# A change to a kernel

A Trainium2 kernel in raw Bass. Each change is traced through the code before it is run; then its result is given, and at the end why.

## The inputs

From the reference program:

~~~python
kernel_name = 'mk_adaln_attn_ffn_d1_seqx_r4_30e63d'
~~~

The reference program's inputs, by name, type and shape:

~~~text
x: float32 [64, 64, 256]
cond_8: float32 [64, 8]
L0_cond_W_base: float32 [256, 256]
L0_cond_b_base: float32 [256]
L0_cond_As: float32 [8, 16, 256]
L0_cond_Bs: float32 [8, 256, 16]
L0_attn_q_w: float32 [256, 256]
L0_attn_k_w: float32 [256, 256]
L0_attn_v_w: float32 [256, 256]
L0_attn_o_w: float32 [256, 256]
L0_attn_cs_w1: float32 [64, 256]
L0_attn_cs_b1: float32 [64]
L0_attn_cs_w2: float32 [16, 64]
L0_attn_cs_b2: float32 [16]
L0_attn_decay_params: float32 [16, 16]
L0_cond2_weight: float32 [8, 256, 256]
L0_cond2_mask: float32 [256, 256]
L0_cond2_bias: float32 [256]
L0_ffn_ln1_g: float32 [256]
L0_ffn_ln1_b: float32 [256]
L0_ffn_ln2_g: float32 [256]
L0_ffn_ln2_b: float32 [256]
L0_ffn_Wq: float32 [256, 256]
L0_ffn_Wk: float32 [256, 256]
L0_ffn_Wv: float32 [256, 256]
L0_ffn_Wo: float32 [256, 256]
L0_ffn_Wg: float32 [256, 8]
L0_ffn_W1: float32 [8, 256, 1024]
L0_ffn_b1: float32 [8, 1024]
L0_ffn_W2: float32 [8, 1024, 256]
L0_ffn_b2: float32 [8, 256]
~~~

## The kernel

This version passes the check below. Parts that the changes do not touch are left out, as marked.

~~~python
import concourse.bass as bass
from concourse import mybir
from contextlib import ExitStack
F32 = mybir.dt.float32
F16 = mybir.dt.float16
U32 = mybir.dt.uint32
I32 = mybir.dt.int32
ALU = mybir.AluOpType
ACT = mybir.ActivationFunctionType
AX_X = mybir.AxisListType.X
P = 128
B, T, D = 64, 64, 256
H, DH = 16, 16
E, R = 8, 16
# ... lines 15 to 17 left out
GB = 4
GT = GB * T
NG = B // GB
NT = GT // P
NR = 4
NTOK = B * T
K = 2
REGION = NTOK + P
NROWS = E * REGION + P
# ... lines 27 to 30 left out
G_AT = 2 * D
ID_AT = G_AT + 2 * E
ROW = ID_AT + 2
WE = 2 * D * F // P
W2_AT = WE // 2
# ... lines 36 to 42 left out
def bass_adaln_attn_ffn(nc, x_t, cond_t, w_base, b_base, lora_a, lora_b, wq, wk, wv, wo, cs_w1, cs_b1, cs_w2,
                        cs_b2, decay, c2_w, c2_mask, c2_bias, ln1_g, ln1_b, ln2_g, ln2_b, fq, fk, fv, fo, fg,
                        fw, fb1, fb2, ident_in, pad_ids, out):
    with ExitStack() as ctx:
# ... lines 47 to 50 left out
        bank = [ctx.enter_context(nc.psum_tensor(f"bank{i}", [P, 512], F32)) for i in range(8)]
# ... lines 52 to 70 left out
        xs = nc.dram_tensor("rows_by_expert", [NROWS, ROW // 2], I32, kind="Internal").ap()
# ... lines 72 to 97 left out
        zeros = sb("zeros", [P, D])
        scale_w = sb("scale_w", [P, 2])
# ... lines 100 to 129 left out
        hn = sb("hn", [P, NT, D])
# ... lines 131 to 141 left out
        lg = sb("lg", [P, NT, E])
# ... lines 143 to 149 left out
        m_tm = sb("m_tm", [P, NT, D])
        acc = sb("acc", [P, NT, D])
        stage = sb("stage", [P, W2_AT])
        halves = sb("halves", [P, 2, W2_AT], F16)
        rows = sb("rows", [P, NT, ROW], F16)
        ln2_rows = sb("ln2_rows", [P, 2, D])
        lower = sb("lower", [P, P])
        ones = sb("ones", [P, P])
        picked = sb("picked", [P, NT, E])
        rank = sb("rank", [P, NT, E])
        tot = sb("tot", [P, NT, E])
        before = sb("before", [P, NT + 1, E])
# ... lines 162 to 166 left out
        pad_row = sb("pad_row", [P, ROW], F16)
        pad_pos = sb("pad_pos", [P, E], U32)
        alone_pos = sb("alone_pos", [P, 1], U32)
# ... lines 170 to 189 left out
        ones_h = sb("ones_h", [1, P], F16)
        id_h = sb("id_h", [P, P], F16)
        srows = sb("srows", [P, UNROLL, ROW], F16)
        sxt = sb("sxt", [P, 2, 2 * CH, P], F16)
# ... lines 194 to 214 stand in the diff
        block = ctx.enter_context(nc.Block())
        loads = [
            (w_base_s, w_base), (lora_a_s, lora_a), (lora_b_s, lora_b), (wq_s, wq), (wk_s, wk), (wv_s, wv),
            (wo_s, wo), (fq_s, fq), (fk_s, fk), (fv_s, fv), (fo_s, fo), (cs_w1_s, cs_w1), (cs_w2_s, cs_w2),
# ... lines 219 to 221 left out
        def _(sp):
            for n in names:
                if n not in software:
                    sp.sem_inc(s[n], START)
            for dst, src in loads:
                sp.dma_start(dst[:], src).then_inc(s["weights_in"], 16)
            for j, src in enumerate((ln1_g, ln1_b)):
                sp.dma_start(lng[:, j, :], src).then_inc(s["weights_in"], 16)
            sp.dma_start(c2_bias_s[:], c2_bias.partition_broadcast(P)).then_inc(s["weights_in"], 16)
            sp.dma_start(cond_all[:], cond_t.partition_broadcast(P)).then_inc(s["weights_in"], 16)
            for e in range(E):
                sp.dma_start(cond_er[e * R:(e + 1) * R, :], cond_t[e, :].partition_broadcast(R)).then_inc(s["weights_in"], 16)
            for j in range(2):
                sp.dma_start(ln2_rows[:, j, :], (ln2_g, ln2_b)[j].partition_broadcast(P)).then_inc(s["weights_in"], 16)
            sp.wait_ge(s["consts_made"], START + CONSTS)
            sp.dma_start(out[NTOK:NTOK + P, :], zeros[:, :]).then_inc(s["zero_rows"], 16)
            sp.dma_start(pad_row[:, ID_AT:ID_AT + 2].bitcast(I32), pad_ids).then_inc(s["zero_rows"], 16)
            sp.dma_start(xt[:, :, :], x_t[:, :, 0:GT]).then_inc(s["xt_in"], 16)
            def weights_in(i):
                sp.wait_ge(s["split_made"], START + i)
                sp.dma_start(stage[:, :], fw[:, bass.ds(i, 1), :].rearrange("p e w -> p (e w)")).then_inc(s["stage_in"], 16)
            def halves_out(i):
# ... lines 244 to 254 stand in the diff
            sp.wait_ge(s["acc_out"], START + NG * 16)
            sp.wait_ge(s["scattered"], 16 + NG * K * NT * 16)
            sp.wait_ge(s["lg_made"], START + NG)
            sp.wait_ge(s["gate_ready"], START + NG)
            sp.wait_ge(s["rows_made"], START + NG)
            sp.wait_ge(s["zero_rows"], START + 32)
            sp.wait_ge(s["xt_in"], START + NG * 16)
            for e in range(E):
                sp.dma_start(w_all[:, e, :, :, :], w_split[:, 2 * e:2 * e + 2, :, :]).then_inc(s[f"w_in{e}"], 16)
                if e == 0:
                    sp.wait_ge(s["pads_out"], E * 16)
                    sp.wait_ge(s["tables_made"], START + 2)
            def load(i, k):
                j = i * UNROLL + k
                row = sp.value_load(tile_row_i[0:1, bass.ds(j, 1)], min_val=0, max_val=E * REGION)
                sp.dma_start(srows[:, k, :].bitcast(I32), xs[bass.ds(row, P), :]).then_inc(s[f"srows_in{k}"], 16)
            for k in range(UNROLL):
                load(0, k)
            with sp.Fori(1, NI) as i:
                for k in range(UNROLL):
                    sp.wait_ge(s["added"], 16 + (i * UNROLL + (k - UNROLL + 1)) * 16)
# ... lines 276 to 282 left out
        def _(pool):
# ... lines 284 to 289 left out
            nc.gpsimd.memset(zeros[:], 0.0).then_inc(s["consts_made"], 1)
            nc.gpsimd.memset(pad_row[:], 0.0).then_inc(s["consts_made"], 1)
            nc.gpsimd.memset(ones_h[:], 1.0).then_inc(s["consts_made"], 1)
            nc.gpsimd.iota(pid_u[:], [[0, 1]], base=0, channel_multiplier=1).then_inc(s["consts_made"], 1)
            nc.gpsimd.iota(tile_ku[:], [[1, NJT]], base=0, channel_multiplier=0).then_inc(s["consts_made"], 1)
            nc.gpsimd.memset(v_pair[:], 0.0).then_inc(s["consts_made"], 1)
            nc.gpsimd.memset(v_decay[:], 0.0).then_inc(s["consts_made"], 1)
            nc.gpsimd.memset(q_decay[:], 0.0).then_inc(s["consts_made"], 1)
            nc.gpsimd.memset(q_block[:], 0.0).then_inc(s["consts_made"], 1)
            nc.gpsimd.memset(k_block[:], 0.0).then_inc(s["consts_made"], 1)
            nc.gpsimd.memset(lam_first[:], 0.0).then_inc(s["consts_made"], 1)
            nc.gpsimd.iota(iota8u[:], [[1, E]], base=0, channel_multiplier=0).then_inc(s["consts_made"], 1)
            pool.wait_ge(s["consts_made"], START + 18)
            nc.gpsimd.affine_select(out=lower[:, :], in_=lower[:, :], compare_op=ALU.is_gt, fill=0.0,
                                    base=0, pattern=[[1, P]], channel_multiplier=-1).then_inc(s["consts_made"], 1)
            pool.wait_ge(s["consts_made"], START + 19)
            for half in range(2):
                rows_ = slice(half * T, half * T + T)
                nc.gpsimd.affine_select(out=causal[rows_, :], in_=causal[rows_, :], compare_op=ALU.is_ge, fill=0.0,
                                        base=0, pattern=[[1, T]], channel_multiplier=-1).then_inc(s["consts_made"], 1)
                pool.wait_ge(s["consts_made"], START + 20 + half)
# ... lines 311 to 321 stand in the diff
            def first_norm(i):
# ... lines 323 to 334 stand in the diff
                    pool.wait_ge(s["max_kept"], START + i * GB + b + 1)
                    if b >= 2:
                        pool.wait_ge(s["st_ready"], START + i * GB + b - 1)
                    G.tensor_tensor(shift[:, b % 2, :, :], row_max[:, b, :].unsqueeze(2).to_broadcast([P, CH * NR, T]),
                                    diag_ones[:, :].unsqueeze(1).to_broadcast([P, CH * NR, T]), ALU.mult).then_inc(s["shift_made"], 1)
            def second_norm(i):
# ... lines 341 to 353 stand in the diff
                tick(i)
                for t in range(NT):
# ... lines 356 to 381 stand in the diff
                G.indirect_dma_start(out=xs[:, :], out_offset=bass.IndirectOffsetOnAxis(ap=pad_pos[:, e:e + 1], axis=0),
                                     in_=pad_row[:, :].bitcast(I32), in_offset=None).then_inc(s["pads_out"], 16)
            with pool.Fori(0, NI) as i:
                for k in range(UNROLL):
                    j = i * UNROLL + k
                    pool.wait_ge(s["added"], 16 + j * 16)
                    pool.wait_ge(s["ye_kept"], START + j + 1)
                    tick(NG + j)
                    G.indirect_dma_start(out=out[:, :], out_offset=bass.IndirectOffsetOnAxis(ap=srows[:, k, ID_AT:ID_AT + 2].bitcast(U32), axis=0),
                                         in_=ys[:, k % 2, :], in_offset=None, compute_op=ALU.add).then_inc(s["added"], 16)
        @block.tensor
        def _(pe):
            def mm(o, l, r, first, last):
                return nc.tensor.matmul(o, l, r, start=first, stop=last, skip_group_check=True)
            def wait(name, v):
                pe.wait_ge(s[name], START + v)
            wait("weights_in", W_IN)
            wait("consts_made", CONSTS)
            wait("derived", 1)
            wait("mask_done", 6)
# ... lines 402 to 406 left out
            def project_tokens(o, w, x):
                for t in range(NT):
                    for c in range(CH):
                        last = mm(o[:, t * D:(t + 1) * D], x[:, c, t * P:(t + 1) * P], w[:, c, :], c == 0, c == CH - 1)
                return last
            def to_features(o, x):
                for c in range(CH):
# ... lines 414 to 425 stand in the diff
                        mm(bank[1][:, o * GT:(o + 1) * GT], w_base_s[:, c, o * P:(o + 1) * P], xt[:, c, :], o == 0 and c == 0, False)
            def conditioned_lora(i):
                wait("lora_kept", i + 1)
                for o in range(CH):
                    last = mm(bank[1][:, o * GT:(o + 1) * GT], lora_b_s[:, o * P:(o + 1) * P], lora_h[:, :], False, True)
                last.then_inc(s["y0_ready"], 1)
            def decay_first(i):
                wait("y0_kept", i + 1)
                wait("x1t_kept", i)
# ... lines 435 to 441 stand in the diff
                for c in range(CH):
                    last = mm(bank[0][:, c * GT:(c + 1) * GT], cs_w2_s[:, c * P:(c + 1) * P], cs_h[0:DC, :], True, True)
                last.then_inc(s["cs2_ready"], 1)
                project(bank[1], wk_s, y0t).then_inc(s["k_ready"], 1)
                project(bank[2], wq_s, y0t).then_inc(s["q_ready"], 1)
            def decayed_scores(i, sequences):
                for b in sequences:
                    if b == 0:
                        wait("lc_kept", i + 1)
                        wait("v_kept", i + 1)
                        wait("k_kept", i + 1)
                        wait("q_kept", i + 1)
                    if b >= 2:
                        wait("s_kept", i * GB + b - 1)
                    for c in range(CH):
                        last = mm(bank[3 * (b % 2)][:, c * NR * T:(c + 1) * NR * T],
                                  k_decay[:, c, b, :, :].rearrange("p a t -> p (a t)"),
                                  q_decay[:, c, b, :, :].rearrange("p r t -> p (r t)"), True, True)
                    last.then_inc(s["s_ready"], 1)
# ... lines 461 to 468 left out
            def output_projection(i):
                wait("y_kept", i + 1)
                project(bank[2], wo_s, yt).then_inc(s["o_ready"], 1)
            def x1_to_tokens(i):
                wait("x1t_kept", i + 1)
                wait("mt_kept", i)
                for t in range(NT):
                    for c in range(CH):
                        last = nc.tensor.transpose(bank[5][:, t * D + c * P:t * D + (c + 1) * P], x1t[:, c, t * P:(t + 1) * P], ident[:, :])
                last.then_inc(s["x1_ready"], 1)
            def mixed(i, g):
                if g == 0:
                    wait("z2_kept", i)
                wait("xg_made", i * E + g + 1)
                for t in range(NT):
                    for c in range(CH):
                        last = mm(bank[4][:, t * D:(t + 1) * D], xg[:, g % 2, c, t * P:(t + 1) * P], c2_w_s[:, c, g, :],
                                  g == 0 and t == 0 and c == 0, g == E - 1 and c == CH - 1)
                last.then_inc(s["z_ready"] if g == E - 1 else s["xg_used"], 1)
            def first_norm(i):
                wait("x1_kept", i + 1)
                wait("hn_made", i * (2 * NT) + NT)
# ... lines 491 to 497 stand in the diff
                wait("z_kept", i + 1)
                project_tokens(bank[4], fv_s, ht).then_inc(s["vb_ready"], 1)
            def by_query(i, b):
# ... lines 501 to 537 left out
            def context_projection(i):
                wait("ctxt_kept", i + 1)
                project_tokens(bank[4], fo_s, ctx_t).then_inc(s["wo_ready"], 1)
            def second_norm(i):
                wait("m_made", i + 1)
                to_features(bank[5], m_tm).then_inc(s["mt_ready"], 1)
            def gating(i):
                wait("mt_kept", i + 1)
                for t in range(NT):
                    for c in range(CH):
                        last = mm(bank[6][:, t * E:(t + 1) * E], ht[:, c, t * P:(t + 1) * P], fg_s[:, c, :], c == 0, c == CH - 1)
                last.then_inc(s["gate_ready"], 1)
# ... lines 550 to 603 stand in the diff
            decay_second(0)
            decayed_scores(0, range(GB))
            attended(0)
            output_projection(0)
            groups(1, finish=False)
# ... lines 609 to 614 stand in the diff
            wait("ranks_kept", NG)
            wait("mt_kept", NG)
            wait("tables_made", 3)
# ... lines 618 to 667 left out
        def _(act):
            def wait(name, v):
                act.wait_ge(s[name], START + v)
# ... lines 671 to 735 left out
            def keep_second_norm(i):
                wait("mt_ready", i + 1)
                nc.scalar.copy(ht[:, :, :], bank[5][:, :].rearrange("p (c t) -> p c t", c=CH)).then_inc(s["mt_kept"], 1)
            def router(i):
                wait("lg_made", i + 1)
                A(ex[:, :, :], lg[:, :, :], ACT.Exp).then_inc(s["ex_made"], 1)
            def put_out(i):
                wait("acc_made", i + 1)
                act.dma_start(out[bass.ds(i * GT, GT), :].rearrange("(n p) d -> p n d", p=P), acc[:, :, :]).then_inc(s["acc_out"], 16)
            def groups(i, finish=True, begin=True):
# ... lines 746 to 759 stand in the diff
                keep_queries(h)
                keep_softmax_values(h)
                if begin:
# ... lines 763 to 768 stand in the diff
            keep_decay_values(0)
            keep_decay_second(0)
            keep_y(0)
            groups(1, finish=False)
            with act.Fori(2, NG) as i:
# ... lines 774 to 779 left out
            wait("split_made", NG)
            wait("split_out", NG * 16)
            def hidden(i, first):
                for k in range(UNROLL):
                    e = act.value_load(tile_e_i[0:1, bass.ds(i * UNROLL + k, 1)], min_val=0, max_val=E - 1)
                    for hf in range(2):
# ... lines 786 to 788 left out
                        for f in range(4):
                            last = A(hid[:, k % 2, hf * 4 + f, :], bank[2 * (k % 2) + hf][:, f * P:(f + 1) * P], ACT.Gelu_apprx_tanh,
                                     scale=1.0 / W_SCALE, bias=b1_all[:, bass.ds(e, 1), hf * 4 + f])
                        last.then_inc(s["h_kept"], 1)
            hidden(0, True)
            with act.Fori(1, NI) as i:
                hidden(i, False)
# ... lines 796 to 802 stand in the diff
                steps[name] += 1
                ins.then_inc(s[name], 1)
                dve.wait_ge(s[name], base + (START + steps[name]))
            def step(ins):
                then(ins, "setup_steps")
# ... lines 808 to 810 left out
            wait("consts_made", CONSTS)
            wait("weights_in", W_IN)
# ... lines 813 to 834 left out
                V.tensor_copy(diag_ones[rows_, :], ident[rows_, rows_]).then_inc(s["mask_done"], 1)
            V.tensor_reduce(par_mask[:, 0:1], ident[:, :].rearrange("p (q a f) -> p q a f", a=2, f=DH)[:, :, 0, :], mybir.AxisListType.XY, ALU.add).then_inc(s["mask_done"], 1)
            V.tensor_reduce(par_mask[:, 1:2], ident[:, :].rearrange("p (q a f) -> p q a f", a=2, f=DH)[:, :, 1, :], mybir.AxisListType.XY, ALU.add).then_inc(s["mask_done"], 1)
            V.tensor_scalar(half_b2[:], cs_b2_s[:], 0.5, None, ALU.mult).then_inc(s["mask_done"], 1)
# ... lines 839 to 843 left out
            V.tensor_scalar(base_01[:, :], base_t[:, :], 0.1, None, ALU.mult).then_inc(s["mask_done"], 1)
            wait("mask_done", 6)
            def keep_lora(i):
                wait("lora_ready", i + 1)
                wait("y0_ready", i)
                V.scalar_tensor_tensor(out=lora_h[:, :].rearrange("p (b t) -> p b t", t=T), in0=bank[0][:, 0:GT].rearrange("p (b t) -> p b t", t=T),
                                       scalar=LORA_SCALE, in1=cond_er[:, bass.ds(i * GB, GB)].unsqueeze(2).to_broadcast([P, GB, T]),
                                       op0=ALU.mult, op1=ALU.mult).then_inc(s["lora_kept"], 1)
            def decays(i):
                steps["decay_steps"] = 0
                def step(ins):
                    then(ins, "decay_steps", i * DECAY_STEPS)
                wait("lc_kept", i + 1)
                wait("q_kept", i)
                for c in range(CH):
                    ins = V.tensor_scalar(lam[:, c * GT:(c + 1) * GT], lc[:, c * GT:(c + 1) * GT], base_01[:, c:c + 1], base_11[:, c:c + 1], ALU.mult, ALU.add)
                step(ins)
                step(V.tensor_scalar(lam[:, :], lam[:, :], LAM_MAX, 0.0, ALU.min, ALU.max))
                starts = lam[:, 0:CH * GT:HALF]
                step(V.tensor_copy(lam_first[:, 0:CH * GT:HALF], starts))
                step(V.memset(starts, 0.0))
                step(V.tensor_tensor_scan(cum[:, :], lam[:, :], lam_first[:, :], 0.0, ALU.mult, ALU.add))
                step(V.reciprocal(cum_mid[:, :], cum[:, HALF - 1:CH * GT:T]))
                first = cum[:, :].rearrange("p (n t) -> p n t", t=T)[:, :, 0:HALF]
                step(V.tensor_tensor(first, first, cum_mid[:, :].unsqueeze(2).to_broadcast([P, CH * GB, HALF]), ALU.mult))
            def inverse_decays(i):
                then(V.reciprocal(cum_inv[:, :], cum[:, :]), "decay_steps", i * DECAY_STEPS)
                assert steps["decay_steps"] == DECAY_STEPS
            def keep_decayed(i):
                wait("k_ready", i + 1)
                wait("s_ready", i * GB)
                for par in range(2):
                    ins = V.scalar_tensor_tensor(out=k_decay[:, :, :, par, :].rearrange("p c b t -> p (c b) t"),
# ... lines 877 to 882 stand in the diff
                    ins = V.tensor_tensor(q_decay[q, :, :, r, :].rearrange("p c b t -> p (c b) t"), bank[2][q, :].rearrange("p (n t) -> p n t", t=T),
                                          cum[q, :].rearrange("p (n t) -> p n t", t=T), ALU.mult)
                ins.then_inc(s["q_kept"], 1)
            def keep_scores(i, b):
                wait("s_ready", i * GB + b + 1)
                wait("y_ready", i)
                V.tensor_tensor(s_decay[:, b, :, :, :].rearrange("p c r t -> p (c r) t"),
                                bank[3 * (b % 2)][:, :].rearrange("p (n t) -> p n t", t=T),
                                causal[:, :].unsqueeze(1).to_broadcast([P, CH * NR, T]), ALU.mult).then_inc(s["s_kept"], 1)
            def keep_x1t(i):
# ... lines 893 to 895 left out
                V.tensor_tensor(x1t[:, :, :], bank[2][:, :].rearrange("p (c t) -> p c t", c=CH), xt[:, :, :], ALU.add).then_inc(s["x1t_kept"], 1)
            def mix_operand(i, g):
                if g == 0:
                    wait("x1t_kept", i + 1)
                if g >= 2:
                    wait("xg_used", i * (E - 1) + g - 1)
                else:
                    wait("z_ready", i)
                V.tensor_tensor(xg[:, g % 2, :, :].rearrange("p c (b t) -> p c b t", t=T),
                                x1t[:, :, :].rearrange("p c (b t) -> p c b t", t=T),
                                cond_all[:, g, bass.ds(i * GB, GB)].unsqueeze(1).unsqueeze(3).to_broadcast([P, CH, GB, T]), ALU.mult).then_inc(s["xg_made"], 1)
            def ffn_step(ins, i):
                then(ins, "ffn_steps", i * FFN_STEPS)
            def norm(i, k):
                for t in range(NT):
                    ins = V.bn_stats(stats[:, t, :], z[:, t, :])
                ffn_step(ins, i)
                tick()
                for t in range(NT):
                    ins = V.bn_aggr(mv[:, t, :], stats[:, t, :])
                ffn_step(ins, i)
                V.tensor_scalar(var_e[:, :], mv[:, :, 1], EPS, None, ALU.add).then_inc(s["var_made"], 1)
            def normalise(i, k):
                wait("rstd_made", i * 2 + k + 1)
                wait("ht_ready", i + k)
                for t in range(NT):
                    V.tensor_scalar(hn[:, t, :], z[:, t, :], mv[:, t, 0:1], rstd[:, t:t + 1], ALU.subtract, ALU.mult).then_inc(s["hn_made"], 1)
            def keep_z(i):
                steps["ffn_steps"] = 0
                wait("z_ready", i + 1)
                V.tensor_tensor(z[:, :, :], bank[4][:, :].rearrange("p (t d) -> p t d", t=NT),
# ... lines 927 to 932 stand in the diff
                wait("kb_ready", i + 1)
                wait("st_ready", i * GB)
                src = bank[7][:, :].rearrange("p (n t) -> p n t", t=T)
# ... lines 936 to 938 left out
                for par in range(2):
                    ins = V.tensor_scalar(k_pair[:, :, :, par, :].rearrange("p c b t -> p (c b) t"), src, par_mask[:, par:par + 1], None, ALU.mult)
                ins.then_inc(s["kb_kept"], 1)
# ... lines 942 to 946 left out
            def keep_weighted(i, t):
# ... lines 948 to 951 left out
                V.tensor_tensor(ctxn[:, t, :].rearrange("p (h a f) -> p h a f", a=2, f=DH),
                                pv[:, :, 0:PV].rearrange("p h (a f) -> p h a f", a=2),
                                sum_inv[:, t, :, :].unsqueeze(3).to_broadcast([P, CH * NR, 2, DH]), ALU.mult).then_inc(s["ctx_kept"], 1)
            def keep_z2(i):
                wait("wo_ready", i + 1)
                V.tensor_tensor(z[:, :, :], bank[4][:, :].rearrange("p (t d) -> p t d", t=NT), z[:, :, :], ALU.add).then_inc(s["z2_kept"], 1)
                wait("z2_kept", i + 1)
                norm(i, 1)
            def finish_z2(i):
# ... lines 961 to 972 stand in the diff
                step(ins)
                tick()
                for t in range(NT):
                    ins = V.max_index(top_i[:, t, :], top[:, t, :], lg[:, t, :])
                step(ins)
                V.tensor_copy(top_f[:, :, :], top_i[:, :, :])
                step(V.tensor_tensor(lg[:, :, :], lg[:, :, :], top[:, :, 0:1].to_broadcast([P, NT, E]), ALU.subtract))
                for j in range(2):
                    ins = V.tensor_tensor(pick[:, :, j, :], iota8[:, :].unsqueeze(1).to_broadcast([P, NT, E]),
                                          top_f[:, :, j:j + 1].to_broadcast([P, NT, E]), ALU.is_equal)
                step(ins)
                V.tensor_tensor(picked[:, :, :], pick[:, :, 0, :], pick[:, :, 1, :], ALU.add).then_inc(s["lg_made"], 1)
# ... lines 985 to 991 stand in the diff
                step(V.tensor_tensor(ex[:, :, :], ex[:, :, :], ex_sum[:, :].unsqueeze(2).to_broadcast([P, NT, E]), ALU.mult))
                step(V.tensor_tensor(ex[:, :, :], ex[:, :, :], picked[:, :, :], ALU.mult))
                step(V.tensor_reduce(two_sum[:, :], ex[:, :, :], AX_X, ALU.add))
                step(V.reciprocal(two_sum[:, :], two_sum[:, :]))
                wait("scattered", i * (K * NT * 16))
# ... lines 997 to 1004 stand in the diff
                step(V.tensor_tensor(rank[:, :, :], rank[:, :, :], region0[:, :].unsqueeze(1).to_broadcast([P, NT, E]), ALU.add))
                for k in range(K):
                    ins = V.tensor_tensor(slot[:, k, :, :], pick[:, :, k, :], rank[:, :, :], ALU.mult)
                step(ins)
                step(V.tensor_reduce(pos_f[:, :, :], slot[:, :, :, :], AX_X, ALU.add))
                V.tensor_copy(pos_u[:, :, :], pos_f[:, :, :]).then_inc(s["pos_made"], 1)
# ... lines 1011 to 1043 stand in the diff
                    maxima(h, b)
                if begin:
                    keep_x1t(i)
                    mix_operand(i, 0)
# ... lines 1048 to 1059 stand in the diff
            mix_operand(0, 0)
            mix_operand(0, 1)
            groups(1, finish=False)
            with dve.Fori(2, NG) as i:
                groups(i)
# ... lines 1065 to 1070 stand in the diff
                then(ins, "table_steps")
            count = before[:, 0, :]
            link(V.tensor_tensor(pad_pos_f[:, :], count, region0[:, :], ALU.add))
            link(V.tensor_scalar(pad_pos_f[:, :], pad_pos_f[:, :], pid[:, 0:1], None, ALU.add))
# ... lines 1075 to 1131 left out
def kernel(x, cond_8, L0_cond_W_base, L0_cond_b_base, L0_cond_As, L0_cond_Bs, L0_attn_q_w, L0_attn_k_w, L0_attn_v_w,
# ... lines 1133 to 1138 left out
    def rows(a):
# ... lines 1140 to 1179 left out
~~~

## The check

Each version is built for the chip and then run in the instruction-level simulator with its race detector on. The run must end, and the outputs must be finite and agree with the reference within bounds. A version can fail by a data race, a semaphore race, a deadlock, NaN or inf, wrong values, a read of memory that it has not written, or a refusal by the build. The simulator fills memory that was never written with NaN and refuses most reads of bytes that still belong to an earlier tile.

## Change 1, to the kernel above

~~~diff
--- before.py
+++ after.py
@@ -194,21 +194,21 @@
         hid = stage[:, :].rearrange("p (k f t) -> p k f t", k=2, f=FC)
         hid_s = halves[:, :, :].rearrange("p s w -> p (s w)").rearrange("p (k s f t) -> p k s f t", k=2, s=2, f=FC)
         ys = sb("ys", [P, 2, D])
-        names = ("weights_in xt_in consts_made mask_done derived setup_steps decay_steps ffn_steps table_steps pool_steps ticks "
+        names = ("weights_in xt_in consts_made mask_done derived setup_steps decay_steps ffn_steps route_steps table_steps row_steps split_steps ticks "
                  "lora_ready lora_kept y0_ready y0_kept cs1_ready cs1_kept cs2_ready lc_kept v_ready v_kept "
                  "k_ready k_kept q_ready q_kept s_ready s_kept y_ready y_kept o_ready x1t_kept "
                  "xg_made xg_used x1_ready x1_kept z_ready z_kept var_made rstd_made hn_made ht_ready ht_kept "
                  "qb_ready qb_kept kb_ready kb_kept vb_ready vb_kept smax_ready max_kept shift_made st_ready p_kept "
                  "pv_ready ctx_kept ctxt_ready ctxt_kept wo_ready z2_kept acc_made mt_ready mt_kept gate_ready lg_made "
-                 "ex_made stage_in split_made split_out m_made rows_made ranks_ready ranks_kept pos_made scattered acc_out "
+                 "logits_kept ex_made stage_in split_made split_out m_made rows_made ranks_ready ranks_kept pos_made scattered acc_out "
                  "pads_out tables_made zero_rows t_ready xt_kept h_ready h_kept hid_split hi_made "
                  "ye_ready ye_kept added ").split()
         names += [f"srows_in{k}" for k in range(UNROLL)] + [f"w_in{e}" for e in range(E)]
         s = {n: sem(n) for n in names}
         CONSTS = 21
-        POOL_STEPS = 4
         DECAY_STEPS = 8
-        FFN_STEPS = 25
+        FFN_STEPS = 6
+        ROUTE_STEPS = 18
         START = 1
         software = ("scattered", "added", "pads_out")
         HALF = T // 2
@@ -244,11 +244,16 @@
                 sp.wait_ge(s["split_made"], START + i + 1)
                 sp.dma_start(w_split[:, bass.ds(i, 1), :, :].rearrange("p e s w -> p (e s) w"),
                              halves[:, :, :]).then_inc(s["split_out"], 16)
-            with sp.Fori(1, NG) as i:
-                weights_in(i - 1)
+            def x_in(i):
                 sp.wait_ge(s["x1t_kept"], START + i)
                 sp.dma_start(xt[:, :, :], x_t[:, :, bass.ds(i * GT, GT)]).then_inc(s["xt_in"], 16)
-                halves_out(i - 1)
+            weights_in(0)
+            x_in(1)
+            with sp.Fori(2, NG) as i:
+                x_in(i)
+                halves_out(i - 2)
+                weights_in(i - 1)
+            halves_out(NG - 2)
             weights_in(NG - 1)
             halves_out(NG - 1)
             sp.wait_ge(s["split_out"], START + NG * 16)
@@ -311,11 +316,9 @@
             pool.wait_ge(s["consts_made"], START + CONSTS)
             pool.wait_ge(s["mask_done"], START + 6)
             G = nc.gpsimd
-            steps = [0]
-            def step(ins, i):
-                steps[0] += 1
-                ins.then_inc(s["pool_steps"], 1)
-                pool.wait_ge(s["pool_steps"], i * POOL_STEPS + (START + steps[0]))
+            def then(ins, name, i, k):
+                ins.then_inc(s[name], 1)
+                pool.wait_ge(s[name], i * 2 + (START + k))
             def tick(n):
                 pool.wait_ge(s["ticks"], START + n)
                 G.tensor_tensor(pool_tick[:, 0:1], pool_tick[:, 1:2], pool_tick[:, 1:2], ALU.mult).then_inc(s["ticks"], 1)
@@ -323,12 +326,11 @@
                 pool.wait_ge(s["var_made"], START + i * 2 + 1)
                 G.tensor_tensor(rstd[:], var_e[:], expo[:], ALU.pow).then_inc(s["rstd_made"], 1)
             def scale_weights(i):
-                steps[0] = 0
                 pool.wait_ge(s["stage_in"], START + i * 16 + 16)
-                step(G.tensor_tensor(stage[:, :], stage[:, :], scale_w[:, 0:1].to_broadcast([P, W2_AT]), ALU.mult), i)
+                then(G.tensor_tensor(stage[:, :], stage[:, :], scale_w[:, 0:1].to_broadcast([P, W2_AT]), ALU.mult), "split_steps", i, 1)
             def split_weights(i):
                 pool.wait_ge(s["split_out"], START + i * 16)
-                step(G.tensor_tensor(halves[:, 0, :], stage[:, :], scale_w[:, 1:2].to_broadcast([P, W2_AT]), ALU.add), i)
+                then(G.tensor_tensor(halves[:, 0, :], stage[:, :], scale_w[:, 1:2].to_broadcast([P, W2_AT]), ALU.add), "split_steps", i, 2)
                 G.tensor_tensor(halves[:, 1, :], stage[:, :], halves[:, 0, :], ALU.subtract).then_inc(s["split_made"], 1)
             def shifts(i):
                 for b in range(GB):
@@ -341,13 +343,14 @@
                 pool.wait_ge(s["var_made"], START + i * 2 + 2)
                 G.tensor_tensor(rstd[:], var_e[:], expo[:], ALU.pow).then_inc(s["rstd_made"], 1)
                 pool.wait_ge(s["hn_made"], START + i * (2 * NT) + 2 * NT)
-                step(G.tensor_tensor(m_tm[:, :, :], hn[:, :, :], ln2_rows[:, 0, :].unsqueeze(1).to_broadcast([P, NT, D]), ALU.mult), i)
+                then(G.tensor_tensor(m_tm[:, :, :], hn[:, :, :], ln2_rows[:, 0, :].unsqueeze(1).to_broadcast([P, NT, D]), ALU.mult), "row_steps", i, 1)
                 G.tensor_tensor(m_tm[:, :, :], m_tm[:, :, :], ln2_rows[:, 1, :].unsqueeze(1).to_broadcast([P, NT, D]), ALU.add).then_inc(s["m_made"], 1)
+            def expert_rows(i, first=False):
                 pool.wait_ge(s["m_made"], START + i + 1)
-                pool.wait_ge(s["scattered"], 16 + i * (K * NT * 16))
-                step(G.tensor_tensor(rows[:, :, 0:D], m_tm[:, :, :], scale_w[:, 1:2].unsqueeze(2).to_broadcast([P, NT, D]), ALU.add), i)
+                if not first:
+                    pool.wait_ge(s["scattered"], 16 + i * (K * NT * 16))
+                then(G.tensor_tensor(rows[:, :, 0:D], m_tm[:, :, :], scale_w[:, 1:2].unsqueeze(2).to_broadcast([P, NT, D]), ALU.add), "row_steps", i, 2)
                 G.tensor_tensor(rows[:, :, D:2 * D], m_tm[:, :, :], rows[:, :, 0:D], ALU.subtract).then_inc(s["rows_made"], 1)
-                assert steps[0] == POOL_STEPS, steps[0]
             def scatter(i):
                 pool.wait_ge(s["rows_made"], START + i + 1)
                 pool.wait_ge(s["pos_made"], START + i + 1)
@@ -356,26 +359,24 @@
                     for k in range(K):
                         G.indirect_dma_start(out=xs[:, :], out_offset=bass.IndirectOffsetOnAxis(ap=pos_u[:, k, t:t + 1], axis=0),
                                              in_=rows[:, t, :].bitcast(I32), in_offset=None).then_inc(s["scattered"], 16)
-            def groups(h, finish=True):
-                g = h - 1
+            def groups(h, finish=True, send=True):
                 if finish:
-                    second_norm(g)
+                    second_norm(h - 1)
+                if send:
+                    scatter(h - 2)
                 scale_weights(h)
                 first_norm(h)
                 if finish:
-                    scatter(g)
+                    expert_rows(h - 1, first=not send)
                 shifts(h)
                 split_weights(h)
-            pool.wait_ge(s["zero_rows"], START + 32)
-            pool.wait_ge(s["mask_done"], START + 6)
-            G.indirect_dma_start(out=xs[:, :], out_offset=bass.IndirectOffsetOnAxis(ap=alone_pos[:, :], axis=0),
-                                 in_=pad_row[:, :].bitcast(I32), in_offset=None).then_inc(s["scattered"], 16)
-            G.indirect_dma_start(out=out[:, :], out_offset=bass.IndirectOffsetOnAxis(ap=pad_row[:, ID_AT:ID_AT + 2].bitcast(U32), axis=0),
-                                 in_=zeros[:, :], in_offset=None, compute_op=ALU.add).then_inc(s["added"], 16)
-            groups(0, finish=False)
-            with pool.Fori(1, NG) as h:
+            groups(0, finish=False, send=False)
+            groups(1, send=False)
+            with pool.Fori(2, NG) as h:
                 groups(h)
             second_norm(NG - 1)
+            scatter(NG - 2)
+            expert_rows(NG - 1)
             scatter(NG - 1)
             pool.wait_ge(s["tables_made"], START + 1)
             for e in range(E):
@@ -414,12 +415,13 @@
                     for t in range(NT):
                         last = nc.tensor.transpose(o[:, c * GT + t * P:c * GT + (t + 1) * P], x[:, t, c * P:(c + 1) * P], ident[:, :])
                 return last
-            def conditioned(i):
+            def lora(i):
                 wait("xt_in", i * 16 + 16)
                 wait("s_kept", i * GB)
                 for c in range(CH):
                     last = mm(bank[0][:, 0:GT], lora_a_s[:, c, :], xt[:, c, :], c == 0, c == CH - 1)
                 last.then_inc(s["lora_ready"], 1)
+            def conditioned(i):
                 wait("y_kept", i)
                 for o in range(CH):
                     for c in range(CH):
@@ -435,7 +437,6 @@
                 for c in range(CH):
                     last = mm(bank[2][0:DC, 0:GT], cs_w1_s[:, c, :], y0t[:, c, :], c == 0, c == CH - 1)
                 last.then_inc(s["cs1_ready"], 1)
-                wait("s_kept", i * GB)
                 project_tokens(bank[3], wv_s, y0t).then_inc(s["v_ready"], 1)
             def decay_second(i):
                 wait("cs1_kept", i + 1)
@@ -491,7 +492,7 @@
                 to_features(bank[5], hn).then_inc(s["ht_ready"], 1)
             def softmax_operands(i):
                 wait("ht_kept", i + 1)
-                wait("ranks_kept", i)
+                wait("logits_kept", i)
                 project(bank[6], fq_s, ht).then_inc(s["qb_ready"], 1)
                 wait("ctxt_kept", i)
                 project(bank[7], fk_s, ht).then_inc(s["kb_ready"], 1)
@@ -550,54 +551,58 @@
             def ranks(i):
                 wait("lg_made", i + 1)
                 pk = picked[:, :, :].rearrange("p t e -> p (t e)")
-                mm(bank[6][:, 0:NT * E], lower[:, :], pk, True, True)
-                mm(bank[6][:, NT * E:2 * NT * E], ones[:, :], pk, True, True).then_inc(s["ranks_ready"], 1)
+                mm(bank[3][:, 0:NT * E], lower[:, :], pk, True, True)
+                mm(bank[3][:, NT * E:2 * NT * E], ones[:, :], pk, True, True).then_inc(s["ranks_ready"], 1)
             def groups(i, finish=True, begin=True):
                 h, g = i - 1, i - 2
+                if begin:
+                    lora(i)
+                if finish:
+                    context_projection(g)
+                if begin:
+                    conditioned(i)
                 mixed(h, 0)
+                if begin:
+                    conditioned_lora(i)
                 mixed(h, 1)
                 if begin:
-                    conditioned(i)
+                    decay_first(i)
                 mixed(h, 2)
                 if begin:
-                    conditioned_lora(i)
+                    decay_second(i)
                 mixed(h, 3)
                 if finish:
                     second_norm(g)
-                if begin:
-                    decay_first(i)
+                mixed(h, 4)
                 if finish:
                     gating(g)
-                mixed(h, 4)
-                if begin:
-                    decay_second(i)
                 mixed(h, 5)
-                x1_to_tokens(h)
-                if finish:
-                    ranks(g)
                 mixed(h, 6)
                 mixed(h, 7)
-                if begin:
-                    decayed_scores(i, (0, 1))
+                x1_to_tokens(h)
+                if begin:
+                    decayed_scores(i, (0, 1, 2))
                 first_norm(h)
                 if begin:
-                    decayed_scores(i, (2, 3))
+                    decayed_scores(i, (3,))
                 softmax_operands(h)
                 if begin:
                     attended(i)
                 by_query(h, 0)
                 by_query(h, 1)
-                if begin:
-                    output_projection(i)
                 for b in range(2, GB):
+                    if b == 2 and begin:
+                        output_projection(i)
                     by_key(h, b - 2)
                     by_query(h, b)
                 by_key(h, GB - 2)
                 weighted(h, 0)
                 by_key(h, GB - 1)
+                if finish:
+                    ranks(g)
                 weighted(h, 1)
                 context_to_features(h)
-                context_projection(h)
+            lora(0)
             conditioned(0)
             conditioned_lora(0)
             decay_first(0)
@@ -609,6 +614,7 @@
             with pe.Fori(2, NG) as i:
                 groups(i)
             groups(NG, begin=False)
+            context_projection(NG - 1)
             second_norm(NG - 1)
             gating(NG - 1)
             ranks(NG - 1)
@@ -746,14 +752,11 @@
                 h, g = i - 1, i - 2
                 if begin:
                     keep_y0(i)
-                if finish:
-                    keep_second_norm(g)
-                if begin:
                     keep_decay_first(i)
                     keep_decay_values(i)
                     keep_decay_second(i)
                 if finish:
-                    router(g)
+                    keep_second_norm(g)
                     put_out(g)
                 keep_x1(h)
                 keep_norm(h)
@@ -763,6 +766,8 @@
                     keep_y(i)
                 for b in range(GB):
                     exponentials(h, b)
+                if finish:
+                    router(g)
                 keep_context(h)
             keep_y0(0)
             keep_decay_first(0)
@@ -796,7 +801,7 @@
         @block.vector
         def _(dve):
             V = nc.vector
-            steps = {"setup_steps": 0, "decay_steps": 0, "ffn_steps": 0, "table_steps": 0}
+            steps = {"setup_steps": 0, "decay_steps": 0, "ffn_steps": 0, "route_steps": 0, "table_steps": 0}
             def wait(name, v):
                 dve.wait_ge(s[name], (16 if name in software else START) + v)
             def then(ins, name, base=0):
@@ -877,6 +882,7 @@
                                                  in0=bank[1][:, :].rearrange("p (n t) -> p n t", t=T), scalar=par_mask[:, par:par + 1],
                                                  in1=cum_inv[:, :].rearrange("p (n t) -> p n t", t=T), op0=ALU.mult, op1=ALU.mult)
                 ins.then_inc(s["k_kept"], 1)
+            def keep_decayed_queries(i):
                 wait("q_ready", i + 1)
                 for r in range(NR):
                     q = slice(32 * r, 32 * r + 32)
@@ -927,6 +933,7 @@
                                 c2_bias_s[:, :].unsqueeze(1).to_broadcast([P, NT, D]), ALU.add).then_inc(s["z_kept"], 1)
                 wait("z_kept", i + 1)
                 norm(i, 0)
+            def first_norm(i):
                 wait("m_made", i)
                 normalise(i, 0)
             def keep_keys(i):
@@ -961,12 +968,14 @@
                 normalise(i, 1)
                 wait("x1_kept", i + 1)
                 V.tensor_tensor(acc[:, :, :], acc[:, :, :], z[:, :, :], ALU.add).then_inc(s["acc_made"], 1)
+            def keep_logits(i):
+                wait("gate_ready", i + 1)
+                V.tensor_copy(lg[:, :, :], bank[6][:, 0:NT * E].rearrange("p (t e) -> p t e", e=E)).then_inc(s["logits_kept"], 1)
             def route(i):
+                steps["route_steps"] = 0
                 def step(ins):
-                    ffn_step(ins, i)
-                wait("gate_ready", i + 1)
-                logits = bank[6][:, 0:NT * E].rearrange("p (t e) -> p t e", e=E)
-                step(V.tensor_copy(lg[:, :, :], logits))
+                    then(ins, "route_steps", i * ROUTE_STEPS)
+                wait("logits_kept", i + 1)
                 tick()
                 for t in range(NT):
                     ins = V.max(top[:, t, :], lg[:, t, :])
@@ -985,7 +994,7 @@
                 wait("lg_made", i + 1)
             def rank_rows(i):
                 def step(ins):
-                    ffn_step(ins, i)
+                    then(ins, "route_steps", i * ROUTE_STEPS)
                 wait("ex_made", i + 1)
                 step(V.tensor_reduce(ex_sum[:, :], ex[:, :, :], AX_X, ALU.add))
                 step(V.reciprocal(ex_sum[:, :], ex_sum[:, :]))
@@ -997,8 +1006,8 @@
                 V.tensor_tensor(rows[:, :, G_AT:ID_AT].bitcast(F32), ex[:, :, :], two_sum[:, :].unsqueeze(2).to_broadcast([P, NT, E]), ALU.mult)
                 V.tensor_copy(rows[:, :, ID_AT:ID_AT + 2].bitcast(I32).rearrange("p t o -> p (t o)"), tok_g[:, :])
                 wait("ranks_ready", i + 1)
-                V.tensor_copy(rank[:, :, :], bank[6][:, 0:NT * E].rearrange("p (t e) -> p t e", e=E))
-                step(V.tensor_copy(tot[:, :, :], bank[6][:, NT * E:2 * NT * E].rearrange("p (t e) -> p t e", e=E)))
+                V.tensor_copy(rank[:, :, :], bank[3][:, 0:NT * E].rearrange("p (t e) -> p t e", e=E))
+                step(V.tensor_copy(tot[:, :, :], bank[3][:, NT * E:2 * NT * E].rearrange("p (t e) -> p t e", e=E)))
                 for t in range(NT):
                     step(V.tensor_tensor(before[:, t + 1, :], before[:, t, :], tot[:, t, :], ALU.add))
                 step(V.tensor_tensor(rank[:, :, :], rank[:, :, :], before[:, 0:NT, :], ALU.add))
@@ -1011,33 +1020,34 @@
                 step(V.tensor_scalar(tok_g[:, :], tok_g[:, :], float(GT), None, ALU.add))
                 V.tensor_copy(before[:, 0, :], before[:, NT, :]).then_inc(s["ranks_kept"], 1)
                 wait("ranks_kept", i + 1)
-                assert steps["ffn_steps"] == FFN_STEPS, steps
+                assert steps["ffn_steps"] in (0, 4, FFN_STEPS) and steps["route_steps"] == ROUTE_STEPS, steps
             def groups(i, finish=True, begin=True):
                 h, g = i - 1, i - 2
+                if begin:
+                    keep_lora(i)
                 if finish:
                     keep_z2(g)
-                mix_operand(h, 2)
+                    finish_z2(g)
+                for e in (2, 3, 4):
+                    mix_operand(h, e)
+                if begin:
+                    decays(i)
+                    inverse_decays(i)
+                mix_operand(h, 5)
+                mix_operand(h, 6)
                 if finish:
-                    finish_z2(g)
-                if begin:
-                    keep_lora(i)
-                mix_operand(h, 3)
-                mix_operand(h, 4)
-                mix_operand(h, 5)
-                if finish:
-                    route(g)
-                mix_operand(h, 6)
-                if begin:
-                    decays(i)
+                    keep_logits(g)
+                if begin:
+                    keep_decayed(i)
                 mix_operand(h, 7)
-                if finish:
-                    rank_rows(g)
-                if begin:
-                    inverse_decays(i)
-                    keep_decayed(i)
+                if begin:
+                    keep_decayed_queries(i)
                 keep_z(h)
                 if begin:
-                    for b in range(GB):
+                    keep_scores(i, 0)
+                first_norm(h)
+                if begin:
+                    for b in range(1, GB):
                         keep_scores(i, b)
                 keep_keys(h)
                 for b in range(2):
@@ -1048,12 +1058,17 @@
                     mix_operand(i, 1)
                 for b in range(2, GB):
                     maxima(h, b)
+                if finish:
+                    route(g)
                 for t in range(NT):
                     keep_weighted(h, t)
+                if finish:
+                    rank_rows(g)
             keep_lora(0)
             decays(0)
             inverse_decays(0)
             keep_decayed(0)
+            keep_decayed_queries(0)
             for b in range(GB):
                 keep_scores(0, b)
             keep_x1t(0)
@@ -1065,6 +1080,7 @@
             groups(NG, begin=False)
             keep_z2(NG - 1)
             finish_z2(NG - 1)
+            keep_logits(NG - 1)
             route(NG - 1)
             rank_rows(NG - 1)
             def link(ins):
~~~

### Trace

1. Hunks in order.
- 194: `pool_steps` becomes `row_steps`, `split_steps`; `route_steps`, split off `ffn_steps`, and `logits_kept` are new; FFN_STEPS 25→6, ROUTE_STEPS 18.
- 244: SP loop reordered: `x_in`, `halves_out(i-2)`, `weights_in(i-1)`; touches `xt`, `stage`, `halves`.
- 311, 323, 341: Pool steps renamed; `expert_rows` split from `second_norm`, its `scattered` wait skipped when `first`.
- 356: Pool `groups` sends with a lag of two. The waits on `zero_rows` and `mask_done` go, and with them two indirect DMAs, one incrementing `scattered` and one `added`.
- 414, 435, 491, 550, 609: PE order; `ranks` moves to bank 3, `context_projection` to the next group.
- 746, 763: ACT order of `keep_second_norm` and `router`.
- 796 to 1065: DVE order; `keep_logits`, `keep_decayed_queries`, `first_norm` split out; rank reads use bank 3.

2. Step counts. Do the build asserts hold? The route half has 4 steps in `route` (max, max_index, subtract, pick). In `rank_rows` it has 6 up to the second reciprocal, then `tot` 1, `before` 2, and five more through `tok_g`: 14. The sum is 18, equal to ROUTE_STEPS. For `ffn_steps`, each `norm` prints two, so 4 per group. The old total of 25 was 5 + 14 + 4 + 2, so two more lie in unprinted lines, and `keep_weighted` (lines 948 to 951 left out) runs twice per group. With those, `rank_rows` inside `groups` sees 2 from `keep_z` and 2 from `keep_weighted`, that is 4; the tail sees 6. Both are in `(0, 4, FFN_STEPS)`. This placement is an inference from the counts, and it agrees with the assert.

3. SP and weights. `weights_in(0)` waits `split_made` START+0. `x_in(1)` waits `x1t_kept` START+1. At i=2: `x_in(2)`, `halves_out(0)`, `weights_in(1)`. Could Pool's `scale_weights(1)`, needing `stage_in` START+32, starve? It needs `x_in(2)` to pass first, hence `x1t_kept` at START+2, made by DVE in `groups(1)`. DVE there needs only `first_norm(0)` and `shifts(0)`, issued by Pool in `groups(0)`. No cycle. `split_steps` takes i*2+1 and i*2+2, and `row_steps` does the same.

4. PE and DVE in `groups(2)`, h=1, g=0. `lora(2)` waits `s_kept` START+8, reached in group 1. `context_projection(0)` gives `wo_ready`, DVE `keep_z2(0)` gives `z2_kept`, and `mixed(1, 0)` waits `z2_kept`. `mix_operand(1, 4)` needs three `xg_used`, from `mixed` 0 to 2. PE's `decay_second(2)` comes before `mixed(1, 3)` and feeds `lc_kept` for `decays(2)`. `mix_operand(1, 6)` needs `mixed(1, 4)`, which follows `second_norm(0)` and so `m_made`; Pool gives that from `second_norm(0)` in its `groups(1)`, after DVE's `finish_z2(0)`. `keep_logits(0)` follows gating, which precedes `mixed(1, 5)`. These close.

5. Scores. PE issues b = 0, 1, 2 before `first_norm`; b=2 waits `s_kept` 2*4+1, given by `keep_scores(2, 0)`, which DVE now runs before `first_norm(h)`. b=3 needs `keep_scores(2, 1)`, after DVE's `first_norm`, and PE's `first_norm` needs `x1_kept` and the `hn_made` that precedes it. No cycle.

6. Bank 3. Does `ranks(0)` overwrite scores still being read? `ranks` waits `lg_made` START+1. DVE issues `route(0)` after all `keep_scores(2, b)`. The Trainium skill describes the VectorE queue as strict FIFO, and PE's `ranks` can start only when the `lg_made` increment of a later DVE instruction fires, after several step waits. Closed. PE then waits for nothing from `rank_rows` before `weighted(1, 1)`, and DVE issues `route` before `keep_weighted`, so that order closes too. ACT `router(0)` waits `lg_made`, which DVE gives after `maxima`, but it now stands behind `exponentials` in ACT's order, so `exponentials` is not blocked.

7. The removed DMAs. `software = ("scattered", "added", "pads_out")` are excluded from SP's `sp.sem_inc(s[n], START)`, so these semaphores begin at 0. Before, the `alone_pos` scatter brought `scattered` to 16 and the zero add brought `added` to 16. That was the 16 in every wait on them, such as `(16 if name in software else START) + v` on DVE, and `16 + i * (K * NT * 16)` on Pool. The remaining printed increments of `scattered` are the ones in `scatter(i)`: K*NT*16 = 64 per group. Does any wait still ask for the lost 16?

8. DVE, first trip of `dve.Fori(2, NG)`, i=2, g=0: `rank_rows(0)` reaches `wait("scattered", i * (K * NT * 16))`, i.e. `scattered >= 16`. The value is 0. The only source is `scatter(0)`, which Pool issues in `groups(2)` after `pool.wait_ge(s["pos_made"], START + 0 + 1)`. `pos_made` is incremented later in the same `rank_rows(0)`. DVE waits for Pool and Pool waits for DVE: a cycle. Pool's `expert_rows(0, first=True)` skips its own wait, but DVE's has no such exception.

9. Could an unprinted line supply the 16? With NG=16, SP waits `scattered >= 16 + NG * K * NT * 16` = 1040, exactly the old alone DMA plus 1024. The passing code had its full total from printed lines, and the diff adds no increment elsewhere.

10. Further on, the same fault repeats. `expert_rows(1)` needs 80 while only `scatter(0)`, 64, precedes it. SP's 1040 exceeds 1024. Pool's final loop waits `added >= 16` at j=0 before its own first increment.

11. Does something else fail earlier? Until the stop, `rows[:, :, 0:2 * D]` is written by Pool in `expert_rows(0)` and not yet read by a scatter. `hn` is rewritten for group 1 after `wait("m_made", i)`, whose increment follows Pool's read of `hn` with a step wait between. `xt` is reloaded after `x1t_kept`. `lg` is written by `keep_logits(0)` and read behind `logits_kept`. `stage` and `halves` are held by `split_made` and `split_out`. None is open.

12. Weighing. The missing 16 on `scattered` stops DVE on every schedule at `rank_rows(0)`, before any scatter; the `added` shortage lies behind it. The reordering elsewhere closes. The forecast is a hang, with DVE on `scattered >= 16` and Pool on `pos_made`.

Verdict before the run: it deadlocks (chance of passing: 3 in 100).

### Result

The version deadlocked.

~~~text
DeadlockException: Deadlock detected!
simulate(): machine quiescent with 10 timeline(s) still parked — deadlock:
  Core 0: DVE waits for PL, PL waits for DVE.
  The program has branches, so an instruction said to be still to come may never run.
  Core 0: DVE is stuck at I-6231 (TensorTensor, kernel.py:1006): scattered (Sem176) is 0 and must be >= 16. PL I-543 (DMACopy, kernel.py:360) would add 16, but comes 8 instructions after I-526, where PL is stuck; 11 more instructions would add to it.
  Core 0: PL is stuck at I-526 (TensorTensor, kernel.py:344): var_made (Sem139) is 4 and must be >= 5. DVE I-5936 (TensorScalarPtr, kernel.py:923) adds 1 on each pass of its loop, and DVE is stuck in that loop at I-6231; 4 more instructions would add to it.
  Core 0: ACT is stuck at I-4954 (RegisterAlu, just before kernel.py:692): y0_ready (Sem115) is 4 and must be >= 5. PE I-1111 (Matmult, kernel.py:396) adds 1 on each pass of its loop, and PE is stuck in that loop at I-6903.
  Core 0: SP is stuck at I-6862 (FusedRegOps, just before kernel.py:249): x1t_kept (Sem132) is 4 and must be >= 5. DVE I-6134 (TensorTensor, kernel.
~~~

## Trying a fix

Steps 7 and 8 found it: line 1006's DVE wait is `rank_rows(0)` lacking the removed DMA's 16 on `scattered`. Pool stops earlier than forecast, at `second_norm(1)`: `var_made` 4 of 5, due from DVE's next trip. Step 10's shortages need the same increments, so both DMAs return.

~~~diff
--- before.py
+++ after.py
@@ -371,4 +371,9 @@
                 shifts(h)
                 split_weights(h)
+            pool.wait_ge(s["zero_rows"], START + 32)
+            G.indirect_dma_start(out=xs[:, :], out_offset=bass.IndirectOffsetOnAxis(ap=alone_pos[:, :], axis=0),
+                                 in_=pad_row[:, :].bitcast(I32), in_offset=None).then_inc(s["scattered"], 16)
+            G.indirect_dma_start(out=out[:, :], out_offset=bass.IndirectOffsetOnAxis(ap=pad_row[:, ID_AT:ID_AT + 2].bitcast(U32), axis=0),
+                                 in_=zeros[:, :], in_offset=None, compute_op=ALU.add).then_inc(s["added"], 16)
             groups(0, finish=False, send=False)
             groups(1, send=False)
~~~

`scattered` and `added` get their first 16 again; DVE passes `rank_rows(0)`, then `keep_z2(1)` and `finish_z2(1)` free Pool for `scatter(0)`. The totals return to 1040 and to 16 before j=0. SP posts `zero_rows` without waiting for Pool's groups, and Pool has already waited for `mask_done`. `scatter(0)` follows the first DMA through `pos_made`. The hang may have hidden a race in the new order, above all on bank 3, whose other users are partly left out. Chance of passing: 80 in 100.

The patched version passed the check.

The run confirms that with both setup DMAs back every wait is met and the reordered kernel ends with correct outputs; the patched version was not run on a chip. The patch cures the fault. It gives up the removal of those DMAs, and Pool again waits for `zero_rows` before its first group. No hunk of the reordering was tested alone. The doubt about bank 3 before the run rested partly on left-out lines; the check reported no race there.

## Why change 1 failed

A wait can pass only if increments that do not themselves depend on it bring the semaphore to its value. The rule is applied from the code: `sp.sem_inc(s[n], START)` leaves out the names in `software`, so before the change the two setup DMAs protected the waits by supplying each base of 16. A chip would hang too: the Trainium skill's page on debugging hangs names unsatisfiable semaphore waits as a cause.

The trace in hindsight. The forecast of a deadlock was right. Steps 7 and 8 decided it. Step 12 is false in "Pool on `pos_made`": Pool is parked on `var_made` in `second_norm(1)`, ahead of `scatter(0)`. The `pos_made` dependency of step 8 is real but lies behind that. The recounts 64, 80, 1040 and 1024 hold, as do 4 + 14 = 18 route steps. Step 2 rested on left-out lines for the two steps in `keep_weighted`; the version did build. Step 10's later shortages, on `scattered` and `added`, were not reached; the patched version has neither, since both DMAs are back. The reordering that steps 3 to 6 closed passes in the patched version.

To carry over. When a change removes an instruction that increments a semaphore, such as a setup DMA that looks like dead work, check whether the waits on that semaphore still count its increment, here the 16 in every wait on `scattered` and `added`.
